# A change to a kernel

A Trainium2 kernel in raw Bass. Each change is traced through the code before it is run; then its result is given, and at the end why.

## The inputs

From the reference program:

~~~python
kernel_name = 'mk_adj_preln_d4_adj_r2_3ebd68'
~~~

The reference program's inputs, by name, type and shape:

~~~text
x: float32 [128, 64, 256]
adj: float32 [64, 64]
L0_gnn_Wq: float32 [256, 256]
L0_gnn_bq: float32 [256]
L0_gnn_Wk: float32 [256, 256]
L0_gnn_bk: float32 [256]
L0_gnn_Wv: float32 [256, 256]
L0_gnn_bv: float32 [256]
L0_gnn_Wo: float32 [256, 256]
L0_gnn_bo: float32 [256]
L1_gnn_w_qkv: float32 [256, 768]
L1_gnn_w_proj: float32 [256, 256]
L1_gnn_b_proj: float32 [256]
L1_gnn_ln_gamma: float32 [256]
L1_gnn_ln_beta: float32 [256]
L2_gnn_W: float32 [256, 256]
L2_gnn_a: float32 [512, 1]
L2_gnn_beta: float32 [1]
L3_gnn_w3_w: float32 [256, 512]
L3_gnn_w3_b: float32 [256]
L3_gnn_u3_w: float32 [256, 256]
L3_gnn_u3_b: float32 [256]
L3_gnn_w4_w: float32 [256, 512]
L3_gnn_w4_b: float32 [256]
L3_gnn_w5_w: float32 [256, 512]
L3_gnn_w5_b: float32 [256]
L3_gnn_u5_w: float32 [256, 256]
L3_gnn_u5_b: float32 [256]
~~~

## The kernel

This version passes the check below. Parts that the changes do not touch are left out, as marked.

~~~python
import concourse.bass as bass
from concourse import mybir
from contextlib import ExitStack
import numpy as np
F32 = mybir.dt.float32
F32R = mybir.dt.float32r
ALU = mybir.AluOpType
ACT = mybir.ActivationFunctionType
AX = mybir.AxisListType
B, N, D = 128, 64, 256
HEADS = 8
HD = D // HEADS
P = 128
EPS = 1e-5
ALPHA = 0.2
TILES = B * N // P
CT = 4
CW = CT * P
CHUNKS = TILES // CT
FT = D // P
BANK = 512
STEPS = 3
MASKED = -3e38
def wait(eng, sem, count):
    if not isinstance(count, int) or count > 0:
        eng.wait_ge(sem, count)
def wait_apart(eng, sem, count):
    if not isinstance(count, int):
        eng.wait_ge(sem, 1)
    eng.wait_ge(sem, count)
class Phase(ExitStack):
    def __init__(self, nc):
        super().__init__()
        self.handles = []
        self.callback(self.clear, nc)
    def semaphore(self, nc, name):
        self.handles.append(nc.alloc_semaphore(name))
        return self.handles[-1]
    def clear(self, nc):
        nc.clear_and_free_semaphores(self.handles)
        nc.all_engine_barrier()
def f32(ap):
    return ap.bitcast(F32)
class Parts:
    def __init__(self, ctx, nc, name, shape):
        self.hi = ctx.enter_context(nc.sbuf_tensor(name + "_hi", shape, F32R))
        self.lo = ctx.enter_context(nc.sbuf_tensor(name + "_lo", shape, F32R))
def product(pe, out, stationary, moving, begins=True, ends=True):
    terms = []
    for s, m in zip(stationary, moving):
        terms += [(s[0], m[0]), (s[0], m[1]), (s[1], m[0])]
    for n, (s, m) in enumerate(terms):
        last = pe.matmul(out, s, m, start=(begins and n == 0),
                         stop=(ends and n == len(terms) - 1))
    return last
def pair(parts, *index):
    return parts.hi[index], parts.lo[index]
def spread_rows(ap, times):
    return ap.rearrange("(a n) -> a n", a=1).to_broadcast([times, ap.shape[0]])
def load_columns(ap):
    return ap.rearrange("(f p) -> p f", p=P)
def attention_phase(nc, x, ident, psum, layers, first_load, later):
    scores, ring = psum
    R = P // HD
    T = 2 * CHUNKS
    SCALE = float(np.float32(1.0) / np.sqrt(np.float32(HD)))
    with Phase(nc) as ctx:
        def sb(name, shape, dt=F32):
            return ctx.enter_context(nc.sbuf_tensor(f"at_{name}", shape, dt))
        def sem(name):
            return ctx.semaphore(nc, f"at_{name}")
# ... lines 72 to 151 left out
        X_CUTS = [0, 1, 3, CHUNKS]
# ... lines 153 to 157 left out
        def exists(c):
            return not isinstance(c, int) or 0 <= c < T
        def layer_of(c, lay):
            return c // CHUNKS if isinstance(c, int) else lay
        def in_first(c, lay):
            return exists(c) and layer_of(c, lay) == 0
        def in_second(c, lay):
            return exists(c) and layer_of(c, lay) == 1
        def x_of(c, lay, t, width):
            return x[:, bass.ds((c - layer_of(c, lay) * CHUNKS) * CT + t, width), :]
# ... lines 168 to 180 left out
        with nc.Block() as block:
            @block.sync
            def _(sp):
# ... lines 184 to 195 left out
                for n, name in enumerate(names):
                    sp.dma_start(stage[:, n, :, :], w1["w" + name]).then_inc(w1_loaded, 16)
                later.load(sp)
            @block.gpsimd
            def _(pool):
# ... lines 201 to 203 left out
                def norms(i, par, lay):
                    of_x, of_o = exists(i + 2), in_second(i - 3, lay)
                    if not (of_x or of_o):
                        return
                    cols = slice(0 if of_x else CT, 2 * CT if of_o else CT)
                    k = i + 2
                    if of_x:
# ... lines 211 to 225 left out
                def shift(i, par, r):
                    pool.wait_ge(s_max, i * R + r + 1)
                    sr = s[:, par, r, :, :, :].rearrange("p t m k -> p (t m) k")
                    pool.tensor_tensor(sr, sr, mx[:, r, :].unsqueeze(2).to_broadcast([P, CT * 2, N]),
                                       ALU.subtract).then_inc(s_shifted, 1)
                def normalise(i, par, r):
                    pool.wait_ge(p_rtotal, i * R + r + 1)
                    sr = s[:, par, r, :, :, :].rearrange("p t m k -> p (t m) k")
                    pool.tensor_tensor(sr, sr, rtotal[:, r, :].unsqueeze(2).to_broadcast([P, CT * 2, N]),
                                       ALU.mult).then_inc(p_ready, 1)
# ... lines 236 to 277 left out
            def _(act):
                def normalise(i, par, lay):
                    act.wait_ge(rstd_ready, i + 3)
                    if exists(i + 1):
                        wait(act, xT_ready, (i + 2) * FT)
                    for t in range(CT):
                        last = act.activation(hn[:, t:t + 1, :], x_of(i + 2, lay, t, 1), ACT.Relu,
                                              bias=shift_by[:, par, t:t + 1], scale=rstd[:, par, t:t + 1])
                    last.then_inc(hn_ready, 1)
                def split_high(c):
                    for f in range(FT):
                        act.wait_ge(xT_ready, c * FT + f + 1)
                        act.activation(hT.hi[:, f, :], ring[:, f, :], ACT.Copy).then_inc(hT_hi_ready, 1)
                def copy_projection(c, n, dst, lay):
                    for m in range(FT):
                        act.wait_ge(qk_ready, c * 2 * FT + n * FT + m + 1)
                        bank = ring[:, (2 + m) if n == 0 else m, :]
                        if layer_of(c, lay) == 0:
                            ins = act.activation(dst[:, m, :], bank, ACT.Identity, bias=col_bias[:, n, m:m + 1])
                        else:
                            ins = act.activation(dst[:, m, :], bank, ACT.Copy)
                        ins.then_inc(qk_copied, 1)
                def exponential(i, par, r):
                    act.wait_ge(s_shifted, i * R + r + 1)
                    act.activation(s[:, par, r, :, :, :], s[:, par, r, :, :, :], ACT.Exp).then_inc(p_exp, 1)
                def copy_v(c, vpar):
                    for g in range(2):
                        act.wait_ge(v_ready, c * 2 + g + 1)
                        act.activation(v[:, vpar, 2 * g:2 * g + 2, :],
                                       ring[:, 2 + g, :].rearrange("p (t c) -> p t c", t=2),
                                       ACT.Copy).then_inc(v_copied, 1)
                def body(i, par, lay):
                    if exists(i - 1):
                        for r in range(R):
                            act.wait_ge(pT_ready, (i - 1) * R + r + 1)
                            act.activation(pT[:, r, :, :].rearrange("p t q -> p (t q)"), ring[:, r, :],
                                           ACT.Copy).then_inc(pT_copied, 1)
                    if exists(i + 1):
                        split_high(i + 1)
# ... lines 317 to 330 left out
                    if exists(i - 1):
                        for g in range(2):
                            act.wait_ge(oT_ready, (i - 1) * 2 + g + 1)
                            act.activation(
                                oT.hi[:].rearrange("p m (t g q) -> p g t m q", t=CT, g=2)[:, g],
                                ring[:, g, :].rearrange("p (t m q) -> p t m q", t=CT, m=FT),
                                ACT.Copy).then_inc(oT_hi_ready, 1)
                    if exists(i):
                        exponential(i, par, R - 1)
# ... lines 340 to 348 left out
                    if isinstance(i, int) and i == -1:
                        act.wait_ge(w_loaded[3], 16)
                        act.activation(parts[0]["o"].hi[:], stage[:, 3, :, :], ACT.Copy).then_inc(w_hi_ready, 1)
                        act.activation(bv_rows[:], col_bias[:, 2, :].unsqueeze(2).to_broadcast([P, FT, P]), ACT.Copy)\
                            .then_inc(bv_spread, 1)
                    if isinstance(i, int) and i == CHUNKS - 3:
                        act.wait_ge(w1_loaded, 16 * len(names))
                        for n in range(len(names)):
                            act.activation(parts[1][names[n]].hi[:], stage[:, n, :, :], ACT.Copy)\
                                .then_inc(w_hi_ready, 1)
                for n in range(3):
                    if n == 1:
                        normalise(-2, 0, 0)
                    act.wait_ge(w_loaded[n], 16)
                    act.activation(parts[0][names[n]].hi[:], stage[:, n, :, :], ACT.Copy).then_inc(w_hi_ready, 1)
                iterations(act, body, 3)
            @block.vector
            def _(dve):
                def carry(sm, count):
                    dve.wait_ge(sm, count)
                    dve.memset(carrier[:], 0.0)
# ... lines 370 to 382 left out
                def o_norm_stats(c, d, op):
                    for t in range(CT):
                        last = dve.bn_stats(stats[:, CT + t, :], o[:, op, t, :])
                    last.then_inc(o_bn, 1)
                    dve.wait_ge(rstd_ready, c + 5)
                    carry(o_bn, d + 1)
                    for t in range(CT):
                        last = dve.bn_aggr(mean_var[:, CT + t, :], stats[:, CT + t, :])
                    last.then_inc(o_stats_ready, 1)
                def split_low(l, which):
                    for n in which:
                        dve.wait_ge(w_hi_ready, l * len(names) + n + 1)
                        dve.tensor_tensor(parts[l][names[n]].lo[:], stage[:, n, :, :], f32(parts[l][names[n]].hi[:]),
                                          ALU.subtract).then_inc(w_lo_ready, 1)
                def sr(par, r):
                    return s[:, par, r, :, :, :].rearrange("p t m k -> p (t m) k")
                def mask_and_max(i, par, r, lay):
                    dve.wait_ge(s_ready, i + 1)
                    dve.scalar_tensor_tensor(
                        sr(par, r), scores[:, r, :].rearrange("p (a k) -> p a k", k=N), SCALE,
                        masks[layer_of(i, lay)][:].unsqueeze(1).to_broadcast([P, CT * 2, N]),
                        ALU.mult, ALU.add).then_inc(s_masked, 1)
                    dve.wait_ge(s_masked, i * R + r + 1)
                    dve.reduce_max(mx[:, r, :], sr(par, r), AX.X).then_inc(s_max, 1)
                def sums(i, par, r):
                    dve.wait_ge(p_exp, i * R + r + 1)
                    dve.reduce_sum(total[:, r, :], sr(par, r), AX.X).then_inc(p_total, 1)
                    dve.wait_ge(p_total, i * R + r + 1)
                    dve.reciprocal(rtotal[:, r, :], total[:, r, :]).then_inc(p_rtotal, 1)
                def take_out(c, g, op, lay):
                    dve.wait_ge(out_ready, c * 2 + g + 1)
                    ob = ring[:, 2 + g, :].rearrange("p (t c) -> p t c", t=2)
                    if layer_of(c, lay) == 0:
                        xc = x_of(c, lay, 2 * g, 2)
                        dve.tensor_tensor(xc, xc, ob, ALU.add).then_inc(x_done, 1)
                    else:
                        dve.tensor_tensor(o[:, op, 2 * g:2 * g + 2, :], ob,
                                          out_bias[1][:].unsqueeze(1).to_broadcast([P, 2, D]),
                                          ALU.add).then_inc(x_done, 1)
                def body(i, par, lay):
# ... lines 423 to 427 left out
                    if exists(i + 1):
                        for f in range(FT):
                            dve.wait_ge(hT_hi_ready, (i + 1) * FT + f + 1)
                            dve.tensor_tensor(hT.lo[:, f, :], ring[:, f, :], f32(hT.hi[:, f, :]),
                                              ALU.subtract).then_inc(hT_lo_ready, 1)
                    if exists(i):
# ... lines 434 to 446 left out
                    if exists(i - 1):
                        c = i - 1
                        for g in range(2):
                            dve.wait_ge(oT_hi_ready, c * 2 + g + 1)
                            dve.tensor_tensor(
                                oT.lo[:].rearrange("p m (t g q) -> p g t m q", t=CT, g=2)[:, g],
                                ring[:, g, :].rearrange("p (t m q) -> p t m q", t=CT, m=FT),
                                f32(oT.hi[:]).rearrange("p m (t g q) -> p g t m q", t=CT, g=2)[:, g],
                                ALU.subtract).then_inc(oT_lo_ready, 1)
                    if exists(i):
# ... lines 457 to 489 left out
            def _(pe):
                def columns(parts_, m):
                    return [pair(parts_, slice(None), k, slice(m * P, (m + 1) * P)) for k in range(FT)]
                hT_moving = [pair(hT, slice(None), k, slice(None)) for k in range(FT)]
                def scores_of(i):
                    for t in range(CT):
                        for g in range(2):
                            tok = slice(t * P + g * N, t * P + (g + 1) * N)
                            for m in range(2):
                                for r in range(R):
                                    rows = slice(r * HD, (r + 1) * HD)
                                    last = pe.matmul(
                                        scores[m * N:(m + 1) * N, r, (2 * t + g) * N:(2 * t + g + 1) * N],
                                        qT[rows, m, tok], kT[rows, m, tok], start=True, stop=True)
                    last.then_inc(s_ready, 1)
                def rows_product(stationary, weight, bank, g, signal, hT_split=None):
                    for t in (2 * g, 2 * g + 1):
                        if hT_split is not None and t % 2 == 1:
                            pe.wait_ge(hT_lo_ready, hT_split)
                        stat = [pair(stationary, slice(None), k, slice(t * P, (t + 1) * P)) for k in range(FT)]
                        mov = [pair(weight, slice(None), k, slice(None)) for k in range(FT)]
                        last = product(pe, ring[:, bank, (t % 2) * D:(t % 2 + 1) * D], stat, mov)
                    last.then_inc(signal, 1)
                def body(i, par, lay):
# ... lines 514 to 555 left out
                    if exists(i - 1):
# ... lines 557 to 560 left out
                        for t in range(CT):
                            for m in range(FT):
                                for r in range(R):
                                    for g in range(2):
                                        rows = slice(g * N, (g + 1) * N)
                                        last = pe.matmul(
                                            ring[r * HD:(r + 1) * HD, g, (t * FT + m) * N:(t * FT + m + 1) * N],
                                            v[rows, 1 - par, t, m * P + r * HD:m * P + (r + 1) * HD],
                                            pT[rows, r, t, m * N:(m + 1) * N], start=True, stop=True)
                                        if t == CT - 1 and m == FT - 1 and r == R - 1:
                                            last.then_inc(oT_ready, 1)
                    if exists(i + 1):
                        c = i + 1
                        own = parts[layer_of(c, lay)]
                        for n, name in enumerate(("q", "k")):
                            if isinstance(i, int) and i == -1:
# ... lines 577 to 581 left out
                            for m in range(FT):
# ... lines 583 to 586 left out
                                if n == 1 and exists(i - 1):
                                    pe.wait_ge(oT_lo_ready, (i - 1) * 2 + m + 1)
                                product(pe, ring[:, (2 + m) if n == 0 else m, :], columns(own[name], m), hT_moving)\
                                    .then_inc(qk_ready, 1)
                        if isinstance(i, int) and i == -1:
                            pe.wait_ge(w_lo_ready, 3)
                        for g in range(2):
                            pe.wait_ge(qk_copied, c * 2 * FT + g + 1)
                            rows_product(hT, own["v"], 2 + g, g, v_ready)
                    if isinstance(i, int) and i == 0:
                        pe.wait_ge(w_loaded[3], 16)
# ... lines 598 to 604 left out
class LaterWeights:
    def __init__(self, nc, ctx, a):
        def sb(name, shape):
            return ctx.enter_context(nc.sbuf_tensor(f"later_{name}", shape, F32))
# ... lines 609 to 614 left out
        self.w_loaded = ctx.enter_context(nc.semaphore("later_w_loaded"))
        self.b_loaded = ctx.enter_context(nc.semaphore("later_b_loaded"))
        self.ext_loaded = ctx.enter_context(nc.semaphore("later_ext_loaded"))
# ... lines 618 to 632 left out
def graph_and_recurrence_phase(nc, x, ident, psum, a, weights, out):
    high, ring = psum
    GROUPS = CHUNKS // 2
    HALVES = 2 * STEPS
    WX = D + 2
    with Phase(nc) as ctx:
        def sb(name, shape, dt=F32):
            return ctx.enter_context(nc.sbuf_tensor(f"gr_{name}", shape, dt))
        def sem(name):
            return ctx.semaphore(nc, f"gr_{name}")
        class Norm:
            def __init__(self, tag):
                self.stats = sb(f"{tag}_stats", [P, CT, 6])
                self.mean_var = sb(f"{tag}_mean_var", [P, CT, 2])
                self.var_eps = sb(f"{tag}_var_eps", [P, CT])
                self.minus_mean = sb(f"{tag}_minus_mean", [P, CT])
                self.rstd = sb(f"{tag}_rstd", [P, 2, CT])
                self.shift_by = sb(f"{tag}_shift_by", [P, 2, CT])
                self.bn_done = sem(f"{tag}_bn_done")
                self.stats_ready = sem(f"{tag}_stats_ready")
                self.steps = sem(f"{tag}_norm_steps")
                self.ready = sem(f"{tag}_norm_ready")
                self.hn_ready = sem(f"{tag}_hn_ready")
# ... lines 656 to 679 left out
        bias_half = sb("bias_half", [P, 2, FT])
        adjT = sb("adjT", [P, P])
        h0 = [sb(f"h0_{q}", [P, FT, CW]) for q in "ab"]
        hp = [Parts(ctx, nc, f"gr_hp_{q}", [P, FT, CW]) for q in "ab"]
        agg = Parts(ctx, nc, "gr_agg", [P, FT, CW])
        hu = sb("hu", [P, FT, CW])
        r = sb("r", [P, FT, CW])
# ... lines 687 to 730 left out
        tok_ready = sem("tok_ready")
        tok_copied = sem("tok_copied")
        hu_ready = sem("hu_ready")
        hu_copied = sem("hu_copied")
        agg_ready = sem("agg_ready")
        agg_hi_ready = sem("agg_hi_ready")
        agg_lo_ready = sem("agg_lo_ready")
        r_ready = sem("r_ready")
        r_added = sem("r_added")
        r_done = sem("r_done")
        z_ready = sem("z_ready")
        z_added = sem("z_added")
        z_done = sem("z_done")
        rh_done = sem("rh_done")
# ... lines 745 to 758 left out
        class Half:
            def __init__(self, g, k):
# ... lines 761 to 782 left out
                self.left_before = group * 2 - 1 if self.k == 1 and not (fixed and group == 0) else None
                self.later = group * (HALVES - 2) + self.k
                self.before_step = STEPS - 1 if self.k == 0 else (self.k - 1) // 2
                even, odd = group * 2 + 2, group * 2 + 3
# ... lines 787 to 794 left out
            def h_before(self):
                return h0[self.other] if self.before_step == 0 else h[self.other]
        def halves(eng, body):
            for k in range(HALVES + 1):
                body(Half(0, k))
            with eng.Fori(1, GROUPS - 2) as g:
                for k in range(1, HALVES + 1):
                    body(Half(g, k))
            for g in range(GROUPS - 2, GROUPS):
                for k in range(1, HALVES + 1):
                    body(Half(g, k))
        def x_of(c, t, width):
            return x[:, bass.ds(c * CT + t, width), :]
        def prep_bank(n):
            return high[:, n % 4, :]
        with nc.Block() as block:
            @block.sync
            def _(sp):
# ... lines 813 to 816 left out
                for g in range(2):
                    sp.dma_start(adjT[g * N:(g + 1) * N, g * N:(g + 1) * N], a["adj"].rearrange("i j -> j i"))\
                        .then_inc(adj_loaded, 16)
                dst = out.rearrange("b n d -> (b n) d").rearrange("(t p) d -> p t d", p=P)
# ... lines 821 to 825 left out
            def _(pool):
                pool.memset(minus_half[:], -0.5).then_inc(const_ready, 1)
                pool.memset(eps[:], EPS).then_inc(const_ready, 1)
                pool.memset(adjT[:], 0.0).then_inc(adj_cleared, 1)
                pool.memset(att[:], 0.0).then_inc(att_cleared, 1)
                pool.wait_ge(const_ready, 2)
                def norm(ln, c, q):
                    pool.wait_ge(ln.stats_ready, c + 1)
                    wait(pool, ln.hn_ready, c - 1)
                    pool.tensor_tensor(ln.var_eps[:], ln.mean_var[:, :, 1], eps[:], ALU.add).then_inc(ln.steps, 1)
                    pool.tensor_scalar(ln.minus_mean[:], ln.mean_var[:, :, 0], -1.0, 1.0, ALU.mult, ALU.mult)\
                        .then_inc(ln.steps, 1)
                    pool.wait_ge(ln.steps, c * 3 + 2)
                    pool.tensor_tensor(ln.rstd[:, q, :], ln.var_eps[:], minus_half[:], ALU.pow).then_inc(ln.steps, 1)
                    pool.wait_ge(ln.steps, c * 3 + 3)
                    pool.tensor_tensor(ln.shift_by[:, q, :], ln.minus_mean[:], ln.rstd[:, q, :], ALU.mult)\
                        .then_inc(ln.ready, 1)
                def shift(c):
                    pool.wait_ge(e_max, c + 1)
                    pool.tensor_tensor(e[:], e[:], mx[:].unsqueeze(2).to_broadcast([P, CT, N]),
                                       ALU.subtract).then_inc(e_shifted, 1)
                def group(g):
                    norm(gn, g * 2 + 2, 0)
                    norm(gn, g * 2 + 3, 1)
                    shift(g * 2 + 2)
                    norm(rn, g * 2 + 2, 0)
                    shift(g * 2 + 3)
                    norm(rn, g * 2 + 3, 1)
# ... lines 854 to 863 left out
            def _(act):
                def normalise(ln, dst, c, q, read=None):
                    if not isinstance(c, int):
                        act.wait_ge(ln.ready, 1)
                    act.wait_ge(ln.ready, c + 1)
                    if read is not None:
                        wait(act, *read)
                    for t in range(CT):
                        last = act.activation(dst[:, t:t + 1, :], x_of(c, t, 1), ACT.Relu,
                                              bias=ln.shift_by[:, q, t:t + 1], scale=ln.rstd[:, q, t:t + 1])
                    last.then_inc(ln.hn_ready, 1)
                def graph_normalise(c, q):
                    normalise(gn, g_hn, c, q, (g_xT_ready, c * FT))
                def graph_high(c):
                    for f in range(FT):
                        act.wait_ge(g_xT_ready, c * FT + f + 1)
                        act.activation(g_hT.hi[:, f, :], ring[:, f, :], ACT.Copy).then_inc(g_hT_hi_ready, 1)
                def copy_hw(c, t):
                    act.wait_ge(hw_ready, c * CT + t + 1)
                    act.activation(hw[:, t, :], ring[:, 2 + t % 2, 0:WX], ACT.Copy).then_inc(hw_copied, 1)
                def exponential(c):
                    act.wait_ge(e_shifted, c + 1)
                    act.activation(e[:], e[:], ACT.Exp).then_inc(e_exp, 1)
                def graph_out(c):
                    wait(act, g_x_done, c)
                    for g in range(2):
                        act.wait_ge(y_ready, c * 2 + g + 1)
                        act.activation(y_neg[:, 2 * g:2 * g + 2, :], ring[:, 2 + g, :].rearrange("p (t c) -> p t c", t=2),
                                       ACT.Relu, scale=-1.0).then_inc(y_read, 1)
                    act.wait_ge(y_read, c * 2 + 2)
                    act.activation(y_neg[:], y_neg[:], ACT.Exp, scale=-1.0).then_inc(y_exp_ready, 1)
                def enter(c, me):
                    for f in range(FT):
                        act.wait_ge(xT_ready, c * FT + f + 1)
                        act.activation(hp[me].hi[:, f, :], ring[:, 2 + f, :], ACT.Copy)
                        act.activation(h0[me][:, f, :], ring[:, 2 + f, :], ACT.Copy).then_inc(h0_hi_ready, 1)
                def body(s):
                    n = s.n
                    if s.step > 0:
                        for q in range(2):
                            act.wait_ge(tok_ready, (s.later - 2) * 2 + q + 1)
                            act.activation(tok[:, 2 * q:2 * q + 2, :],
                                           ring[:, q, :].rearrange("p (t d) -> p t d", t=2), ACT.Copy)\
                                .then_inc(tok_copied, 1)
                    if not s.first:
                        for m in range(FT):
                            act.wait_ge(z_added, (n - 1) * FT + m + 1)
                            act.activation(z[:, m, :], z[:, m, :], ACT.Tanh, bias=bias_half[:, 0, m:m + 1], scale=0.5)\
                                .then_inc(z_done, 1)
                    if not s.last:
                        act.wait_ge(hu_ready, n * FT + 1)
                        act.activation(hu[:, 0, :], ring[:, 2, :], ACT.Copy).then_inc(hu_copied, 1)
                    if not s.first:
                        act.wait_ge(rh_done, n)
                        act.activation(rhp.hi[:], r[:], ACT.Copy).then_inc(rh_hi_ready, 1)
                    if s.graph_b is not None:
                        exponential(s.graph_b)
                    if not s.last:
                        act.wait_ge(hu_ready, (n + 1) * FT)
                        act.activation(hu[:, 1, :], ring[:, 3, :], ACT.Copy).then_inc(hu_copied, 1)
                    if s.graph_a is not None:
                        graph_high(s.graph_a)
                    if not s.last:
                        for m in range(FT):
                            act.wait_ge(agg_ready, n * FT + m + 1)
                            act.activation(agg.hi[:, m, :], high[:, m, :], ACT.Copy).then_inc(agg_hi_ready, 1)
                    if not s.first:
                        for m in range(FT):
                            act.wait_ge(hv_ready, (n - 1) * FT + m + 1)
                            act.activation(hv[:, m, :], high[:, 2 + m, :], ACT.Tanh, bias=bias[:, 2, m:m + 1])\
                                .then_inc(hv_done, 1)
                    if s.graph_a is not None:
                        copy_hw(s.graph_a, 0)
                        copy_hw(s.graph_a, 1)
                    if s.enters is not None:
                        enter(s.enters, s.other)
                    if s.norm is not None and s.k == 4:
                        normalise(rn, hn[0], s.norm, 0, (agg_ready, (n - 3) * FT))
                    for m in range(FT):
                        if not s.first:
                            act.wait_ge(h_done, (n - 1) * FT + m + 1)
                            if s.before_step < STEPS - 1:
                                act.activation(hp[s.other].hi[:, m, :], h[s.other][:, m, :], ACT.Copy)\
                                    .then_inc(h_hi_ready, 1)
                    for m in range(FT):
                        if not s.last:
                            act.wait_ge(r_added, n * FT + m + 1)
                            act.activation(r[:, m, :], r[:, m, :], ACT.Tanh, bias=bias_half[:, 1, m:m + 1], scale=0.5)\
                                .then_inc(r_done, 1)
                    if s.graph_a is not None:
                        copy_hw(s.graph_a, 2)
                        copy_hw(s.graph_a, 3)
                    if s.graph_b is not None:
                        graph_out(s.graph_b)
                    if s.norm is not None and s.k == 5:
                        normalise(rn, hn[1], s.norm, 1, (agg_ready, (n - 3) * FT))
                    if s.graph_norm is not None:
                        graph_normalise(s.graph_norm, 0 if s.k == 0 else 1)
                graph_normalise(0, 0)
                act.wait_ge(wa_steps, 2)
                act.activation(g_w.hi[:], w_ext[:], ACT.Copy).then_inc(gw_hi_ready, 1)
                act.activation(wa2.hi[:], w_ext[:, :, D + 1:D + 2].to_broadcast([P, FT, P]), ACT.Copy)\
                    .then_inc(gw_hi_ready, 1)
                graph_high(0)
                graph_normalise(1, 1)
                for n, m in enumerate(mats):
                    act.wait_ge(wT_ready, n + 1)
                    act.activation(wT[m].hi[:], prep_bank(n).rearrange("p (k o) -> p k o", k=FT), ACT.Copy,
                                   scale=0.5 if m == "u5" else 1.0).then_inc(wT_hi_ready, 1)
                for t in range(CT):
                    copy_hw(0, t)
                graph_high(1)
                exponential(0)
# ... lines 977 to 987 left out
            def _(dve):
# ... lines 989 to 1002 left out
                def recurrence_stats(c):
                    x_stats(rn, c, g_x_done)
                def graph_low(c):
                    for f in range(FT):
                        dve.wait_ge(g_hT_hi_ready, c * FT + f + 1)
                        dve.tensor_tensor(g_hT.lo[:, f, :], ring[:, f, :], f32(g_hT.hi[:, f, :]),
                                          ALU.subtract).then_inc(g_hT_lo_ready, 1)
                def graph_scores(c):
                    dve.wait_ge(s2_ready, c + 1)
                    dve.wait_ge(hw_copied, (c + 1) * CT)
                    for g in range(2):
                        rows = slice(g * N, (g + 1) * N)
                        s2 = ring[rows, 2, :].rearrange("p (t g j) -> p t g j", g=2, j=N)[:, :, g, :]
                        last = dve.tensor_tensor(e[rows, :, :], s2,
                                                 hw[rows, :, D:D + 1].to_broadcast([N, CT, N]), ALU.add)
                    last.then_inc(e_sum, 1)
                    dve.wait_ge(e_sum, c + 1)
# ... lines 1020 to 1025 left out
                def graph_attention(c):
                    dve.wait_ge(e_exp, c + 1)
                    dve.reduce_sum(total[:], e[:], AX.X).then_inc(e_total, 1)
                    dve.wait_ge(e_total, c + 1)
                    dve.reciprocal(rtotal[:], total[:]).then_inc(e_rtotal, 1)
                    dve.wait_ge(e_rtotal, c + 1)
                    wait(dve, attT_ready, c)
                    for g in range(2):
                        rows = slice(g * N, (g + 1) * N)
                        last = dve.tensor_tensor(att[rows, :, g, :], e[rows, :, :],
                                                 rtotal[rows, :].unsqueeze(2).to_broadcast([N, CT, N]), ALU.mult)
                    last.then_inc(att_ready, 1)
                def copy_attT(c):
                    wait(dve, y_ready, c * 2)
                    dve.wait_ge(attT_ready, c + 1)
                    dve.tensor_tensor(attT[:], ring[:, 2, :].rearrange("p (t q) -> p t q", q=P),
                                      beta_ident[:].unsqueeze(1).to_broadcast([P, CT, P]), ALU.add)\
                        .then_inc(attT_copied, 1)
                def graph_out(c):
                    for g in range(2):
                        dve.wait_ge(y_read, c * 2 + g + 1)
                        xc = x_of(c, 2 * g, 2)
                        dve.scalar_tensor_tensor(xc, ring[:, 2 + g, :].rearrange("p (t c) -> p t c", t=2), 0.0, xc,
                                                 ALU.max, ALU.add).then_inc(x_plus_pos, 1)
                    dve.wait_ge(x_plus_pos, c * 2 + 2)
                    dve.wait_ge(y_exp_ready, c + 1)
                    xc = x_of(c, 0, CT)
                    dve.tensor_tensor(xc, xc, y_neg[:], ALU.add).then_inc(g_x_done, 1)
                def enter(c, me):
                    for f in range(FT):
                        dve.wait_ge(h0_hi_ready, c * FT + f + 1)
                        dve.tensor_tensor(hp[me].lo[:, f, :], ring[:, 2 + f, :], f32(hp[me].hi[:, f, :]),
                                          ALU.subtract).then_inc(h0_lo_ready, 1)
                def leave(c):
                    for q in range(2):
                        dve.wait_ge(final_ready, c * 2 + q + 1)
                        xc = x_of(c, 2 * q, 2)
                        dve.tensor_tensor(xc, xc, ring[:, 2 + q, :].rearrange("p (t d) -> p t d", t=2),
                                          ALU.add).then_inc(x_done, 1)
                def update(s, m):
                    n = s.n
                    old, new = s.h_before(), h[s.other]
                    dve.wait_ge(hv_done, (n - 1) * FT + m + 1)
                    dve.tensor_tensor(hv[:, m, :], hv[:, m, :], old[:, m, :], ALU.subtract).then_inc(hv_minus_h, 1)
                    dve.wait_ge(hv_minus_h, (n - 1) * FT + m + 1)
                    dve.scalar_tensor_tensor(hv[:, m, :], z[:, m, :], 1.0, hv[:, m, :], ALU.add, ALU.mult)\
                        .then_inc(hv_gated, 1)
                    dve.wait_ge(hv_gated, (n - 1) * FT + m + 1)
                    dve.scalar_tensor_tensor(new[:, m, :], hv[:, m, :], 0.5, old[:, m, :], ALU.mult, ALU.add)\
                        .then_inc(h_done, 1)
                def body(s):
                    n = s.n
                    if not s.first:
                        dve.wait_ge(r_done, n * FT)
                        dve.scalar_tensor_tensor(r[:], r[:], 1.0, s.h_before()[:], ALU.add, ALU.mult).then_inc(rh_done, 1)
                        dve.wait_ge(rh_hi_ready, n)
                        dve.tensor_tensor(rhp.lo[:], r[:], f32(rhp.hi[:]), ALU.subtract).then_inc(rh_lo_ready, 1)
                    if s.graph_b is not None:
                        graph_attention(s.graph_b)
                    if s.graph_a is not None:
                        graph_low(s.graph_a)
                    if not s.last:
                        for m in range(FT):
                            dve.wait_ge(agg_hi_ready, n * FT + m + 1)
                            dve.tensor_tensor(agg.lo[:, m, :], high[:, m, :], f32(agg.hi[:, m, :]),
                                              ALU.subtract).then_inc(agg_lo_ready, 1)
                    if s.stats is not None:
                        recurrence_stats(s.stats)
                    if s.graph_stats is not None:
                        x_stats(gn, s.graph_stats)
                    if not s.first:
                        dve.wait_ge(z_done, n * FT)
                        update(s, 0)
                    if s.graph_b is not None:
                        copy_attT(s.graph_b)
                    if not s.first:
                        update(s, 1)
                    if not s.last:
                        dve.wait_ge(hu_copied, (n + 1) * FT)
                        for m in range(FT):
                            dve.wait_ge(r_ready, n * FT + m + 1)
                            dve.tensor_tensor(r[:, m, :], ring[:, m, :], hu[:, m, :], ALU.add).then_inc(r_added, 1)
                    if s.enters is not None:
                        enter(s.enters, s.other)
                    if not s.first and s.before_step < STEPS - 1:
                        for m in range(FT):
                            dve.wait_ge(h_hi_ready, (s.later - 1) * FT + m + 1)
                            dve.tensor_tensor(hp[s.other].lo[:, m, :], h[s.other][:, m, :],
                                              f32(hp[s.other].hi[:, m, :]), ALU.subtract).then_inc(h_lo_ready, 1)
                    if not s.last:
                        for m in range(FT):
                            dve.wait_ge(z_ready, n * FT + m + 1)
                            dve.tensor_tensor(z[:, m, :], high[:, m, :], hu[:, m, :], ALU.add).then_inc(z_added, 1)
                    if s.graph_a is not None:
                        graph_scores(s.graph_a)
                    if s.graph_b is not None:
                        graph_out(s.graph_b)
                    if s.leaves is not None:
                        leave(s.leaves)
                x_stats(gn, 0)
                dve.wait_ge(weights.ext_loaded, 16 * 6)
                for n in range(2):
                    last = dve.tensor_tensor(wa_terms[:, :, 0:D] if n == 0 else wa_terms[:, :, D:2 * D], w_ext[:, :, 0:D],
                                             a_rows[:, n, :].unsqueeze(1).to_broadcast([P, FT, D]), ALU.mult)
                last.then_inc(wa_steps, 1)
                dve.wait_ge(wa_steps, 1)
                for n in range(2):
                    last = dve.reduce_sum(w_ext[:, :, D + n], wa_terms[:, :, n * D:(n + 1) * D], AX.X)
                last.then_inc(wa_steps, 1)
                x_stats(gn, 1)
                dve.wait_ge(weights.w_loaded, 16 * 3)
                dve.tensor_tensor(w_stage[:, :, :, 0:D], w_stage[:, :, :, 0:D], w_stage[:, :, :, D:2 * D], ALU.add)\
                    .then_inc(halves_added, 1)
                dve.wait_ge(gw_hi_ready, 1)
                dve.tensor_tensor(g_w.lo[:], w_ext[:], f32(g_w.hi[:]), ALU.subtract).then_inc(gw_lo_ready, 1)
                dve.wait_ge(gw_hi_ready, 2)
                dve.tensor_tensor(wa2.lo[:], w_ext[:, :, D + 1:D + 2].to_broadcast([P, FT, P]), f32(wa2.hi[:]),
                                  ALU.subtract).then_inc(gw_lo_ready, 1)
                graph_low(0)
# ... lines 1145 to 1151 left out
                for n, m in enumerate(mats):
                    dve.wait_ge(wT_hi_ready, n + 1)
                    bank = prep_bank(n).rearrange("p (k o) -> p k o", k=FT)
                    dve.scalar_tensor_tensor(wT[m].lo[:], bank, 0.5 if m == "u5" else 1.0, f32(wT[m].hi[:]),
                                             ALU.mult, ALU.subtract).then_inc(wT_lo_ready, 1)
                dve.wait_ge(att_cleared, 1)
# ... lines 1158 to 1172 left out
            def _(pe):
                def columns(parts_, m):
                    return [pair(parts_, slice(None), k, slice(m * P, (m + 1) * P)) for k in range(FT)]
                def moving(parts_):
                    return [pair(parts_, slice(None), k, slice(None)) for k in range(FT)]
                def transposes(rows, bank, signal):
                    for f in range(FT):
                        for t in range(CT):
                            last = pe.transpose(ring[:, bank + f, t * P:(t + 1) * P], rows[:, t, f * P:(f + 1) * P],
                                                ident[:])
                        last.then_inc(signal, 1)
                def graph_rows(c):
                    pe.wait_ge(gn.hn_ready, c + 1)
                    transposes(g_hn, 0, g_xT_ready)
                def graph_product(c, t):
                    stat = [pair(g_hT, slice(None), k, slice(t * P, (t + 1) * P)) for k in range(FT)]
                    product(pe, ring[:, 2 + t % 2, 0:WX], stat, moving(g_w)).then_inc(hw_ready, 1)
                def graph_s2(c):
                    pe.wait_ge(hw_copied, c * CT + 3)
                    product(pe, ring[:, 2, :], moving(wa2), moving(g_hT)).then_inc(s2_ready, 1)
                def graph_attT(c):
                    pe.wait_ge(att_ready, c + 1)
                    for t in range(CT):
                        last = pe.transpose(ring[:, 2, t * P:(t + 1) * P],
                                            att[:, t, :, :].rearrange("p g j -> p (g j)"), ident[:])
                    last.then_inc(attT_ready, 1)
                def graph_aggregate(c):
                    pe.wait_ge(attT_copied, c + 1)
                    for g in range(2):
                        for t in (2 * g, 2 * g + 1):
                            last = pe.matmul(ring[:, 2 + g, (t % 2) * D:(t % 2 + 1) * D], attT[:, t, :],
                                             hw[:, t, 0:D], start=True, stop=True)
                        last.then_inc(y_ready, 1)
                def enter(c, q):
                    pe.wait_ge(rn.hn_ready, c + 1)
                    transposes(hn[q], 2, xT_ready)
                def body(s):
                    n = s.n
                    if not s.last:
                        if s.step > 0:
                            pe.wait_ge(h_done, (n - 1) * FT)
                            pe.wait_ge(r_added, n * FT)
                            for q in range(2):
                                for t in (2 * q, 2 * q + 1):
                                    for f in range(FT):
                                        at = (t % 2) * D + f * P
                                        last = pe.transpose(ring[:, q, at:at + P],
                                                            h[s.me][:, f, t * P:(t + 1) * P], ident[:])
                                last.then_inc(tok_ready, 1)
                        if s.step == 0:
                            pe.wait_ge(h0_lo_ready, (s.chunk + 1) * FT)
                        else:
                            pe.wait_ge(h_lo_ready, (s.later - 1) * FT)
                        if s.left is not None:
                            pe.wait_ge(x_done, (s.left + 1) * 2)
                        if s.left_before is not None:
                            pe.wait_ge(x_done, (s.left_before + 1) * 2)
                        if s.left is None and not s.first:
                            pe.wait_ge(hu_copied, n * FT)
                        if s.after_a is not None:
                            pe.wait_ge(e_sum, s.after_a + 1)
                        if s.after_b is not None:
                            pe.wait_ge(x_plus_pos, (s.after_b + 1) * 2)
                        for m in range(FT):
                            product(pe, ring[:, 2 + m, :], columns(wT["u3"], m), moving(hp[s.me])).then_inc(hu_ready, 1)
                        if s.step > 0:
                            pe.wait_ge(tok_copied, (s.later - 1) * 2)
                        if s.graph_a is not None:
                            if s.step == 0:
                                pe.wait_ge(r_added, n * FT)
                            graph_rows(s.graph_a)
                        if not s.first:
                            pe.wait_ge(z_added, n * FT)
                        rows = hn[s.me] if s.step == 0 else tok
                        for m in range(FT):
                            for t in range(CT):
                                last = pe.matmul(high[:, m, t * P:(t + 1) * P], rows[:, t, m * P:(m + 1) * P],
                                                 adjT[:], start=True, stop=True)
                            last.then_inc(agg_ready, 1)
                    if not s.first:
                        pe.wait_ge(rh_lo_ready, n)
                        for m in range(FT):
                            product(pe, high[:, 2 + m, :], columns(wT["u5"], m), moving(rhp), begins=False)\
                                .then_inc(hv_ready, 1)
                    if s.enters is not None or s.graph_a is not None or s.graph_b is not None:
                        pe.wait_ge(hu_copied, (n + 1) * FT)
                    if s.enters is not None:
                        enter(s.enters, s.other)
                    if s.graph_a is not None:
                        pe.wait_ge(g_hT_lo_ready, (s.graph_a + 1) * FT)
                        graph_product(s.graph_a, 0)
                        graph_product(s.graph_a, 1)
                    if s.graph_b is not None:
                        graph_attT(s.graph_b)
                    if not s.last:
                        pe.wait_ge(agg_lo_ready, (n + 1) * FT)
                        if s.step == 0 and not s.first and s.graph_a is None:
                            pe.wait_ge(r_added, n * FT)
                        for m in range(FT):
                            product(pe, ring[:, m, :], columns(wT["w4"], m), moving(agg)).then_inc(r_ready, 1)
                    if s.graph_a is not None:
                        for t in (2, 3):
                            pe.wait_ge(hw_copied, s.graph_a * CT + t - 1)
                            graph_product(s.graph_a, t)
                    if s.graph_b is not None:
                        graph_aggregate(s.graph_b)
                    if not s.last:
                        for m in range(FT):
                            product(pe, high[:, m, :], columns(wT["w3"], m), moving(agg)).then_inc(z_ready, 1)
                    if s.graph_a is not None:
                        graph_s2(s.graph_a)
                    if s.leaves is not None:
                        pe.wait_ge(h_done, n * FT)
                        if s.enters is not None:
                            pe.wait_ge(h0_lo_ready, (s.enters + 1) * FT)
                        elif not s.last:
                            pe.wait_ge(hu_copied, (n + 1) * FT)
                        else:
                            pe.wait_ge(x_done, s.leaves * 2)
                        for q in range(2):
                            for t in (2 * q, 2 * q + 1):
                                for f in range(FT):
                                    at = (t % 2) * D + f * P
                                    last = pe.transpose(ring[:, 2 + q, at:at + P],
                                                        h[s.other][:, f, t * P:(t + 1) * P], ident[:])
                            last.then_inc(final_ready, 1)
                    if not s.last:
                        if not s.first:
                            pe.wait_ge(hv_done, n * FT)
                        for m in range(FT):
                            product(pe, high[:, 2 + m, :], columns(wT["w5"], m), moving(agg), ends=False)
                graph_rows(0)
                pe.wait_ge(halves_added, 1)
# ... lines 1306 to 1341 left out
def build(nc, a, out):
    with ExitStack() as ctx:
        x = ctx.enter_context(nc.sbuf_tensor("x", [P, TILES, D], F32))
        ident = ctx.enter_context(nc.sbuf_tensor("ident", [P, P], F32))
        scores = ctx.enter_context(nc.psum_tensor("scores", [P, 4, BANK], F32))
        ring = ctx.enter_context(nc.psum_tensor("ring", [P, 4, BANK], F32))
        ident_steps = ctx.enter_context(nc.semaphore("ident_steps"))
        ctx.enter_context(nc.allow_non_contiguous_dma(reason="small transposed and replicated loads"))
        with nc.Block() as block:
            @block.gpsimd
            def _(pool):
                pool.memset(ident[:], 0.0).then_inc(ident_steps, 1)
                pool.wait_ge(ident_steps, 1)
                pool.affine_select(out=ident[:], in_=ident[:], compare_op=ALU.not_equal, fill=1.0, base=0,
                                   pattern=[[-1, P]], channel_multiplier=1).then_inc(ident_steps, 1)
                pool.wait_ge(ident_steps, 2)
        def rows(ap):
            return ap.rearrange("(k p) n -> p k n", p=P)
        adj = a["adj"]
        wqkv = rows(a["L1_gnn_w_qkv"])
        first = dict(adj=adj, wq=rows(a["L0_gnn_Wq"]), wk=rows(a["L0_gnn_Wk"]), wv=rows(a["L0_gnn_Wv"]),
                     wo=rows(a["L0_gnn_Wo"]), bq=a["L0_gnn_bq"], bk=a["L0_gnn_bk"], bv=a["L0_gnn_bv"],
                     bo=a["L0_gnn_bo"])
        second = dict(wq=wqkv[:, :, 0:D], wk=wqkv[:, :, D:2 * D], wv=wqkv[:, :, 2 * D:3 * D],
                      wo=rows(a["L1_gnn_w_proj"]), bo=a["L1_gnn_b_proj"], gamma=a["L1_gnn_ln_gamma"],
                      beta=a["L1_gnn_ln_beta"])
        weights = LaterWeights(nc, ctx, a)
        attention_phase(nc, x, ident, (scores, ring), (first, second), a["x"], weights)
        graph_and_recurrence_phase(nc, x, ident, (scores, ring), a, weights, out)
INPUTS = ["x", "adj", "L0_gnn_Wq", "L0_gnn_bq", "L0_gnn_Wk", "L0_gnn_bk", "L0_gnn_Wv", "L0_gnn_bv",
# ... lines 1372 to 1375 left out
def kernel(**inputs):
# ... lines 1377 to 1382 left out
    for name in INPUTS:
        v = np.ascontiguousarray(inputs[name])
        arrays[f"in_{name}"] = v
        handles[name] = nc.dram_tensor(f"in_{name}", v.shape, mb.dt.from_np(v.dtype), kind="ExternalInput").ap()
    out = nc.dram_tensor("out_x", (B, N, D), mb.dt.float32, kind="ExternalOutput").ap()
# ... lines 1388 to 1391 left out
~~~

## The check

Each version is built for the chip and then run in the instruction-level simulator with its race detector on. The run must end, and the outputs must be finite and agree with the reference within bounds. A version can fail by a data race, a semaphore race, a deadlock, NaN or inf, wrong values, a read of memory that it has not written, or a refusal by the build. The simulator fills memory that was never written with NaN and refuses most reads of bytes that still belong to an earlier tile.

## Change 1, to the kernel above

~~~diff
--- before.py
+++ after.py
@@ -1236,19 +1236,26 @@
                         for m in range(FT):
                             product(pe, ring[:, 2 + m, :], columns(wT["u3"], m), moving(hp[s.me])).then_inc(hu_ready, 1)
                         if s.step > 0:
-                            pe.wait_ge(tok_copied, (s.later - 1) * 2)
+                            wait_apart(pe, tok_copied, (s.later - 1) * 2)
                         if s.graph_a is not None:
                             if s.step == 0:
                                 pe.wait_ge(r_added, n * FT)
                             graph_rows(s.graph_a)
                         if not s.first:
-                            pe.wait_ge(z_added, n * FT)
+                            wait_apart(pe, z_added, n * FT)
                         rows = hn[s.me] if s.step == 0 else tok
-                        for m in range(FT):
-                            for t in range(CT):
-                                last = pe.matmul(high[:, m, t * P:(t + 1) * P], rows[:, t, m * P:(m + 1) * P],
-                                                 adjT[:], start=True, stop=True)
-                            last.then_inc(agg_ready, 1)
+                        for t in range(CT):
+                            for turn in range(2):
+                                for g in range(2):
+                                    m = 1 - turn if g == 0 else turn
+                                    own = slice(g * N, (g + 1) * N)
+                                    for c in range(2):
+                                        f = m * P + c * N
+                                        last = pe.matmul(
+                                            high[c * N:(c + 1) * N, m, t * P + g * N:t * P + (g + 1) * N],
+                                            rows[own, t, f:f + N], adjT[own, own], start=True, stop=True)
+                                    if t == CT - 1 and turn == 1:
+                                        last.then_inc(agg_ready, 1)
                     if not s.first:
                         pe.wait_ge(rh_lo_ready, n)
                         for m in range(FT):
~~~

### Trace

1. The diff, hunk by hunk (one hunk, TensorE `body` of the recurrence phase).
 - (a) `pe.wait_ge(tok_copied, ...)` becomes `wait_apart`; same semaphore, same count.
 - (b) `pe.wait_ge(z_added, n * FT)` becomes `wait_apart`; same semaphore, same count.
 - (c) The aggregation matmuls become a loop over `t`, `turn`, `g`, `c`. Each reads `rows[own, t, f:f + N]` (`hn` or `tok`) and `adjT[own, own]`, and writes `high[c*64:(c+1)*64, m, ...]`, banks 0 and 1 of `high`.
 - (d) `agg_ready` is incremented when `t == CT - 1 and turn == 1`, once per `g`.

2. `wait_apart`. With an integer count it is the old wait. Inside `Fori` it adds `wait_ge(sem, 1)` first. The loop starts at group 1, after group 0 has raised `tok_copied` and `z_added` several times, so 1 is already reached and the real count follows. The `>= 1` wait guards nothing; the engine instruction after the pair is covered by the full count. ScalarE uses the same form in `act.wait_ge(ln.ready, 1)`. Neither semaphore is cleared before the phase ends, so no clear can cross these waits.

3. The values. Old form: `out[f, j] = sum_i rows[i, f] * adjT[i, j]` over 128 tokens, 128 features of block `m`, columns `t*128..t*128+127`. `adjT` is zeroed by `pool.memset(adjT[:], 0.0)` and only the blocks `adjT[g*N:(g+1)*N, g*N:(g+1)*N]` are loaded, so column `j` of graph `g` takes only tokens of graph `g`. New form: stationary [64 tokens, 64 features from `f = m*128 + c*64`], moving [64, 64], output partitions `c*64..c*64+63`, columns `t*128 + g*64` onward. Feature `m*128 + c*64 + i` lands on partition `c*64 + i` of bank `m`, as before. Only zero terms are dropped.

4. Coverage. `turn=0`: g=0 gives m=1, g=1 gives m=0. `turn=1`: g=0 gives m=0, g=1 gives m=1. All four (g, m) pairs occur per `t`, each for both `c`: 8 matmuls per `t`, 32 in all, each 64×64, which is 2 banks × 128 × 512 elements. Highest column: 3·128 + 64 + 64 = 512, the end of the bank. Highest feature: 128 + 64 + 64 = 256 = D. Every element that `agg.hi` and `agg.lo` read is written in each half step.

5. The flags. Every matmul has `start=True, stop=True`. The Trainium skill, "PSUM — Partial Sum Buffer", states that a first matmul clears the written-bits of its bank and quadrants and leaves the data. Nothing accumulates onto these outputs; the later `w3` product into `high[:, m, :]` begins with its own start. The open group `w5` (`ends=False`) then `u5` (`begins=False`) lives in `high[:, 2 + m, :]`, banks 2 and 3, which the new starts do not touch.

6. Operand legality. Stationary and moving both start at partition `g*64` (0 or 64); the output starts at `c*64` (0 or 64). The Trainium skill, "TensorE: Matmul & The Clock Gate", requires the row position to follow the start partition of both operands and the column position to follow the output's start, at 0/32/64/96. Both hold. Operands are fp32 in SBUF, the output fp32 in PSUM within one bank. The allocations of `hn` and `tok` are left out; the old slices of them span the same bytes.

7. `agg_ready` counts. Issue order for t=3: (turn 0, g0, bank 1), (turn 0, g1, bank 0), (turn 1, g0, bank 0, increment), (turn 1, g1, bank 1, increment). Two increments per half step, equal to FT. For n=0 the value goes 1, 2; ScalarE waits `n*FT + m + 1` = 1 for bank 0 and 2 for bank 1. For n=7 the value goes 15, 16 and the waits are 15 and 16. Is bank 0 complete at the first increment? Its last write is (t=3, turn 1, g0, c=1), which carries the increment, and the same skill page states that matmuls start and end in program order, so one increment on the last covers the earlier ones. After it only bank 1 is written, so ScalarE's read of bank 0 meets no TensorE write there. Bank 1's last write carries the second increment.

8. Readers of `rows` released by `agg_ready`. `normalise(rn, hn[..], ..., (agg_ready, (n - 3) * FT))` waits for a multiple of FT, that is the second increment, on the last of all 32 matmuls, as in the old loop. The overwrite of `tok` follows `tok_ready`, raised by later transposes on TensorE. `z_added` at `n*FT` still precedes the first new write, so VectorE's reads of banks 0 and 1 from the previous half step are finished.

9. Row tiles against banks. This is the new hazard: the old matmuls used the whole array, the new ones use row tile 0 (g=0) and row tile 64 (g=1). The PSUM page warns that different row tiles must not write one bank at the same time, that software has to synchronise them, and that two such writes into one bank and quadrant raise the collision error. The sequence, as (row tile, bank):
 - t=0: (0, b1) ×2, (64, b0) ×2, (0, b0) ×2, (64, b1) ×2.
 - t=1: (0, b1) ×2, (64, b0) ×2, (0, b0) ×2, (64, b1) ×2; t=2 and t=3 repeat it.

10. Is any bank written by both row tiles back to back? Within a turn the two tiles go to different banks. At the change of turn they do not. Matmuls 3 and 4 are row tile 64 into bank 0, partitions 0–63 then 64–127, columns 64–127. Matmuls 5 and 6 are row tile 0 into bank 0, the same partitions, columns 0–63. Same bank, same quadrants, different row tiles; disjoint columns do not help, since the rule goes by bank and quadrant. Between them stands no wait, no drain and no full-array matmul. At the change of `t`, matmuls 7 and 8 (64, b1) are followed by 9 and 10 (0, b1) in the same way.

11. Does the array serialise them? Matmul 5 needs row tile 0, last used by matmuls 1 and 2, which end before 3 and 4 in program order. Nothing makes 5 wait for the end of 3 (same quadrants, tile (64, 0)) or 6 for the end of 4. Different row tiles run concurrently, with starts a few nanoseconds apart, while each matmul streams 64 fp32 columns. In-order completion does not exclude overlap. By contrast `scores_of` ties bank `r` to row tile `r`, and the attention output ties bank `g` to row tile `g`; there one bank never sees two row tiles. The new loop sends both tiles to both banks.

12. Forecast. Counts, coverage, flags and operands close at steps 2 to 8. The one fault is the unordered pair of step 10, first met in `Half(0, 0)` at t=0, where the (turn 0, g1) writes to `high` bank 0 are followed by the (turn 1, g0) writes to that bank. No semaphore orders them on any schedule. The expected failure is a PSUM bank conflict between row tiles, reported as a data race.

Verdict before the run: it fails with a data race (chance of passing: 30 in 100).

### Result

The version failed with a data race.

~~~text
PsumBankConflict: PSUM bank conflict (core 0): PE WRITE(scores) and the earlier PE WRITE(scores) both use PSUM bank 0, partitions 0-31, and nothing orders them: the earlier instruction is PE instruction #7305 and engine PE is only synchronized with PE instructions through #7290. PSUM collision: two Tensor Engine matmuls from different row tiles (stationary operands at SBUF partitions 64 and 0, tiling mode 64x64) write the same PSUM bank quadrant (partitions 0-63 and 0-63) without ordering. The PE array runs different row tiles of one tiling mode concurrently; on trn2 this is NRT error 1004 (PSUM_COLLISION) at 4 or more fp32 columns per matmul and silently wrong sums at 1-2 columns.
Prior Instruction I-10616 :  PE Matmult out=[dt.float32@scores_set+64:[[2048, 64], [1, 64]]] in=[dt.float32@gr_adjT_set+8256:[[128, 64], [1, 64]], dt.float32@gr_hn_a_set+65536:[[1024, 64], [1, 64]]] start_tensor_calc=True stop_tensor_calc=True tile_size=(64, 64) tile_position=(64, 0) 
Current Instruction I-10618 :  PE Matmult out=[dt.float32@scores_set:[[2048, 64], [1, 64]]] in=[dt.float32@gr_adjT_set:[[128, 64], [1, 64]], dt.float32@gr_hn_a_set:[[1024, 64], [1, 64]]] start_tensor_calc=True stop_tensor_calc=True tile_size=(64, 64) tile_position=(0, 0) 
~~~

## Trying a fix

Step 10 found it: I-10616 is its row tile 64 write to bank 0 (`tile_position=(64, 0)`), I-10618 the row tile 0 write. A repair must order each bank's change of row tile; with `turn` outermost, one completion wait on a TensorE semaphore orders both banks.

~~~diff
--- before.py
+++ after.py
@@ -734,4 +734,5 @@
         hu_copied = sem("hu_copied")
         agg_ready = sem("agg_ready")
+        agg_turned = sem("agg_turned")
         agg_hi_ready = sem("agg_hi_ready")
         agg_lo_ready = sem("agg_lo_ready")
@@ -1245,6 +1246,8 @@
                             wait_apart(pe, z_added, n * FT)
                         rows = hn[s.me] if s.step == 0 else tok
-                        for t in range(CT):
-                            for turn in range(2):
+                        for turn in range(2):
+                            if turn == 1:
+                                wait_apart(pe, agg_turned, n + 1)
+                            for t in range(CT):
                                 for g in range(2):
                                     m = 1 - turn if g == 0 else turn
@@ -1257,4 +1260,6 @@
                                     if t == CT - 1 and turn == 1:
                                         last.then_inc(agg_ready, 1)
+                                    elif t == CT - 1 and g == 1:
+                                        last.then_inc(agg_turned, 1)
                     if not s.first:
                         pe.wait_ge(rh_lo_ready, n)
~~~

Within a turn each bank has one row tile. The last matmul of turn 0 raises `agg_turned` once per half step, so the wait for `n + 1` covers all 16 before turn 1, and `agg_ready` still rises twice, bank 0 first. The next half step's switch lies behind `z_added`. New risks are one more semaphore and a symbolic wait in `Fori`; its count is reached by TensorE's own earlier matmul, so no deadlock is expected. Chance of passing: 87 in 100.

The patched version passed the check.

The run confirms that the patch cures the fault under the check; the patched version was not run on a chip. One wait per half step orders both banks, and all 32 small matmuls stay. Given up is any overlap between the two turns, and one more semaphore is used. A repair need not order the change of row tile, as the try put it; it can also avoid the change by the bank choice: the attention output keeps bank `g` to row tile `g`, but here the copies into `agg` would have to follow the new layout.

## Why change 1 failed

The rule comes from the Trainium skill ("PSUM — Partial Sum Buffer"): different row tiles must not write one bank at the same time unless software orders them. The original loop was protected because its full-array matmuls had no row tiles to collide. A chip would be harmed: the page reports error 1004 from 4 fp32 columns, and these matmuls write 64.

The trace in hindsight. The forecast was right; steps 10 and 11 decided it. Steps 2, 7 and 8 rest on `n` and `group`, set in the left-out lines of `__init__`; the line for `later` is printed. Step 6 lacked the allocations; the message shows `hn_a` as fp32 with rows of 1024 elements. The operand `hn_a` in place of `tok` confirms step 0; the message does not name the half step, likely `Half(0, 0)`. The overlap timing of step 11 was not measured, and the bank 1 pair of step 10 was not reported by itself; in the patched version it too is ordered, by the same wait. That version keeps both `wait_apart` calls of the change and two `agg_ready` increments per half step, which supports steps 2 and 7 in the simulator.

To carry over. When a full-array matmul is split into row tiles, list (row tile, bank, quadrants) for every matmul in issue order, across loop turns as well as within them. Check that wherever a bank and quadrant is written from two row tiles of one tiling mode, something orders the writes, such as a wait for the completion of the earlier one; program order alone does not.
